# Four-sequence transformer with attention, feed-forward, expert adapter and conditional norms

A Trainium2 kernel in raw Bass, and a series of changes to it. Each change is traced through the code, then its result is given.

The kernel lays its work on a tick line: eight attentions of 64 units each, with dense stages (norms, projections, feed-forwards, an expert adapter) planned beside them by `at` into `EVENTS`. Each engine's queue walks the ticks in order. PE computes scores, transposes and matmuls; DVE takes the maxima and ACT the exponentials, and the two share PSUM copies and dense epilogues; Pool handles masks and residual terms; the sync queue moves most of the data. Queries and keys are split into three bf16 parts held in slices of `gT`, sent to DRAM and loaded back stacked, and `gT` also holds the feed-forward hidden rows. Counting semaphores such as `parts_out`, `lo_done`, `ff_done` and `wo_done` order producers, readers and buffer reuse.

## The inputs

The reference program's inputs, by name, type and shape:

~~~text
x: float32 [4, 512, 256]
condB_gatescore: float32 [4]
itok_B_0_15: int32 [4]
itok_B_0_7: int32 [4]
itok_B_34_63: int32 [4]
fside_Bx16xSxS_0: float32 [4, 16, 512, 512]
mask_Bx1xSxS_bk0: bool [4, 1, 512, 512]
L0_cond_Wq: float32 [256, 256]
L0_cond_bq: float32 [256]
L0_cond_Wk: float32 [256, 256]
L0_cond_bk: float32 [256]
L0_cond_Wv: float32 [256, 256]
L0_cond_bv: float32 [256]
L0_cond_Wo: float32 [256, 256]
L0_cond_bo: float32 [256]
L0_cond_W1: float32 [256, 1024]
L0_cond_b1: float32 [1024]
L0_cond_W2: float32 [1024, 256]
L0_cond_b2: float32 [256]
L0_cond_gamma1: float32 [256]
L0_cond_beta1: float32 [256]
L0_cond_gamma2: float32 [256]
L0_cond_beta2: float32 [256]
L1_cond_down_W: float32 [64, 256]
L1_cond_down_b: float32 [64]
L1_cond_up_W: float32 [256, 64]
L1_cond_up_b: float32 [256]
L1_cond_expert_W: float32 [16, 64, 64]
L1_cond_expert_b: float32 [16, 64]
L1_cond_domain_emb: float32 [16, 64]
L1_cond_ln_gamma: float32 [256]
L1_cond_ln_beta: float32 [256]
L2_cond_Wi: float32 [8, 256, 1024]
L2_cond_bi: float32 [8, 1024]
L2_cond_Wo: float32 [8, 1024, 256]
L2_cond_bo: float32 [8, 256]
L2_cond_gamma: float32 [8, 256]
L2_cond_beta: float32 [8, 256]
L3_cond_W_ada: float32 [256, 512]
L3_cond_b_ada: float32 [512]
L3_cond_Wq: float32 [256, 256]
L3_cond_bq: float32 [256]
L3_cond_Wk: float32 [256, 256]
L3_cond_bk: float32 [256]
L3_cond_Wv: float32 [256, 256]
L3_cond_bv: float32 [256]
L3_cond_Wo: float32 [256, 256]
L3_cond_bo: float32 [256]
L3_cond_W1: float32 [256, 1024]
L3_cond_b1: float32 [1024]
L3_cond_W2: float32 [1024, 256]
L3_cond_b2: float32 [256]
L3_cond_g2: float32 [256]
L3_cond_beta2: float32 [256]
~~~

## The kernel

This version passes the check below. Parts that the changes do not touch are left out, as marked.

~~~python
from contextlib import ExitStack
import concourse.bass as bass
from concourse import mybir
P = 128
B, S, D, F = 4, 512, 256, 1024
H, DH = 16, 16
NT = S // P
ND = D // P
NF = F // P
A = 64
E16, E8 = 16, 8
GH = 4
HH = H // 2
UNITS = H * NT
QUADS = UNITS // GH
BATCH = 4 * GH
BATCHES = UNITS // BATCH
PT_RING = 8
ROW_RING = 32
BIAS_RING = 6
NEG = -1e30
PARTS_Q = 5
PARTS_K = 3
STACK = [(0, 2, 0, 0), (2, 3, 1, 0), (5, 3, 2, 0)]
ALU = mybir.AluOpType
ACT = mybir.ActivationFunctionType
AX_X = mybir.AxisListType.X
# ... lines 28 to 31 left out
TWO_PI = 6.283185307179586
PI_HI = 6.28125
PI_MID = round((TWO_PI - PI_HI) * 2 ** 23) / 2 ** 23
PI_LO = TWO_PI - PI_HI - PI_MID
PI_LIMIT = 3.1415925
ROUND = 12582912.0
RSQRT_MAGIC = 1597463007.0
ATTENTIONS = [(0, 0), (1, 0), (2, 0), (0, 1), (3, 0), (1, 1), (2, 1), (3, 1)]
ATT = {sl: a for a, sl in enumerate(ATTENTIONS)}
ALL_UNITS = UNITS * len(ATTENTIONS)
BIASED = {a: n for n, a in enumerate(a for a, (_, l) in enumerate(ATTENTIONS) if l == 1)}
TURN_LAG = 2
ACT_LAG = 3
BIAS_AT = 3
VEC_LAG = 3
SUM_AT = 17
VALUES_AT = 8
SPREAD_AT = 21
SPREAD_COPY_AT = 22
NORM_AT = 23
EVENTS = []
SLOTS = 4
RSQRT_STEPS = 4 + 3 * 3
def at(tick, engine, step, *args):
    EVENTS.append((tick, engine, step, args))
def plan_norm(t, s, k):
    for i in range(2):
        at(t + i, "v", "stats", s, k, i)
    for i in range(RSQRT_STEPS):
        at(t + 2 + i // SLOTS, f"v{i % SLOTS}", "rsqrt", s, k, i)
    for i in range(2):
        if k in (3, 4, 5):
            at(t + 3 + i, "v", "apply", s, k, i)
            at(t + 5 + i, "v", "apply_late", s, k, i)
        else:
            at(t + 5, "v", "apply", s, k, i)
    if k == 1:
        at(t + 6, "p", "res_l0", s)
    if k == 6:
        at(t + 6, "p", "res_l3", s)
def plan_turn(t, s, k):
    at(t, "pe", "turn_tokens", s, k)
    at(t + 1, "v", "feature_half", s, k)
    at(t + 1, "a", "feature_half", s, k)
def plan_qkv(t, s, l):
    for c in range(2):
        for i in (2 * c, 2 * c + 1):
            u = t + 6 * c
            at(u + i % 2, "pe", "qk", s, l, i)
            at(u + 1, "a", "hi", s, l, i)
            at(u + 2, "v", "rest", s, l, i)
            at(u + 3, "a", "mid", s, l, i)
            at(u + 4, "v", "lo", s, l, i)
            at(u + 4, "sp", "parts", s, l, i)
    at(t + 2, "pe", "v", s, l, 0)
    at(t + 3, "v", "v", s, l, 0)
    at(t + 4, "pe", "v", s, l, 1)
    at(t + 5, "v", "v", s, l, 1)
def plan_ffn(t, s, f):
    for j, (dt, da) in enumerate(zip((0, 0, 1, 3, 4, 5, 7, 8), (1, 1, 1, 5, 5, 5, 8, 8))):
        at(t + dt, "pe", "hidden", s, f, j)
        at(t + da, "a", "gelu", s, f, j)
    for i in range(NT):
        at(t + 9 + i, "pe", "ff_out", s, f, i)
    at(t + 11, "v", "ff_add", s, f, 0)
    at(t + 13, "v", "ff_add", s, f, 1)
def plan_out(t, s, l):
    for i in range(2):
        at(t + i, "pe", "project", s, l, i)
        at(t + i + 1, "v", "residual", s, l, i)
def qkv0(t, s):
    plan_turn(t, s, 0)
    plan_qkv(t + 3, s, 0)
def block0(t, s):
    plan_turn(t, s, 1)
    plan_ffn(t + 3, s, 0)
    t += 17
    at(t, "pe", "turn_expert", s)
    plan_turn(t, s, 2)
    at(t + 1, "v", "expert", s)
    at(t + 3, "pe", "down", s)
    at(t + 3, "a", "down", s)
    at(t + 5, "pe", "expert", s)
    at(t + 5, "a", "expert", s)
    at(t + 6, "pe", "up", s)
    at(t + 6, "v", "up_add", s, 0)
    at(t + 7, "v", "up_add", s, 1)
def block2(t, s):
    plan_turn(t, s, 3)
    at(t + 1, "p", "res_l2", s)
    plan_ffn(t + 3, s, 1)
def qkv3(t, s):
    plan_turn(t, s, 4)
    plan_qkv(t + 3, s, 1)
def block3(t, s):
    plan_turn(t, s, 5)
    plan_ffn(t + 3, s, 2)
    at(t + 17, "a", "store", s)
def norm(k):
    return lambda t, s: plan_norm(t, s, k)
STACKS_AT = [(-6, 5)] + [(-28, 4)] * 2 + [(-7, 4)] + [(-28, 4)] * 3 + [(-7, 4)]
BESIDE = [
    [(0, norm(0), 1), (6, qkv0, 1), (24, norm(0), 2)],
    [(11, qkv0, 2), (12, norm(1), 0), (23, block0, 0), (48, norm(3), 0), (55, block2, 0), (72, norm(4), 0)],
    [(21, block0, 1), (15, norm(1), 1), (22, norm(5), 0), (46, qkv3, 0), (47, norm(3), 1), (58, block2, 1),
     (54, norm(0), 3), (76, norm(4), 1)],
    [(15, qkv0, 3), (19, norm(1), 2), (27, block0, 2), (28, norm(5), 1), (52, norm(3), 2)],
    [(11, qkv3, 1), (12, norm(6), 0), (23, block2, 2), (40, block3, 0), (41, norm(4), 2), (48, norm(5), 2)],
    [(11, qkv3, 2), (12, norm(1), 3), (23, block0, 3), (48, norm(3), 3)],
    [(11, block2, 3), (12, norm(6), 1), (28, block3, 1), (29, norm(4), 3), (36, norm(5), 3), (45, qkv3, 3)],
    [(9, norm(6), 2), (15, block3, 2)],
    [(9, norm(6), 3), (15, block3, 3)],
]
OUTPUT_AT = [None, 8, 8, 12, 8, 8, 8, 8, 8]
for _a, (_s, _l) in enumerate(ATTENTIONS):
    for _c, _t in enumerate(STACKS_AT[_a]):
        at(UNITS * _a + _t, "a" if _a + _c == 0 else "sp", "stack", _s, _l, _c)
plan_norm(-20, 0, 0)
at(-14, "v", "setup_scale")
qkv0(-14, 0)
at(10, "v", "setup_angles")
at(10, "a", "setup_sin")
at(20, "v", "setup_silu")
at(21, "pe", "setup")
at(22, "v", "setup_weights")
for _a, _stages in enumerate(BESIDE):
    if _a:
        plan_out(UNITS * _a + OUTPUT_AT[_a], *ATTENTIONS[_a - 1])
    for _t, _plan, _s in _stages:
        _plan(UNITS * _a + _t, _s)
def last_tick(engine, step, *args):
    return max(t for t, e, st, a in EVENTS if e == engine and st == step and a[:len(args)] == args)
def first_tick(engine, step, *args):
    return min(t for t, e, st, a in EVENTS if e == engine and st == step and a[:len(args)] == args)
# ... lines 166 to 182 left out
LAST = max(e[0] for e in EVENTS)
FIRST = min(e[0] for e in EVENTS)
def dense_steps(engine):
    steps = {}
    for t, e, step, args in EVENTS:
        if e == engine:
            steps.setdefault(t, []).append((step, args))
    return steps
def order(engine, step, key):
    found = sorted(((t, n, key(args)) for n, (t, e, st, args) in enumerate(EVENTS) if e == engine and st == step),
                   key=lambda x: x[:2])
    out = {}
    for _, _, k in found:
        out.setdefault(k, len(out))
    return out
TURN = order("pe", "turn_tokens", lambda a: a)
NTH = {(s, k): sum(1 for x in TURN if x[1] == k and TURN[x] < n) for (s, k), n in TURN.items()}
FFN = order("pe", "hidden", lambda a: a[:2])
QKV = order("pe", "qk", lambda a: a[:2])
OUTP = order("pe", "project", lambda a: a[:2])
QKV_BEFORE = {sf: sum(1 for t, e, st, a in EVENTS if e == "pe" and st == "qk" and a[2] == 0 and t < t0)
              for t0, sf in sorted((t, a[:2]) for t, e, st, a in EVENTS if e == "pe" and st == "hidden" and a[2] == 0)}
ADAPT = order("pe", "down", lambda a: a[0])
assert QKV == ATT and OUTP == ATT and all(ADAPT[s] == s for s in range(B))
V_LOAD = {"stats": 8, "rsqrt": 2, "apply": 9, "apply_late": 9, "feature_half": 7, "rest": 8, "lo": 8, "v": 8, "residual": 14,
          "ff_add": 12, "expert": 3, "up_add": 7}
A_LOAD = {"feature_half": 7, "hi": 7, "mid": 7, "gelu": 10, "down": 20, "expert": 6}
def copy_sides():
    load = {}
    for t, e, step, _ in EVENTS:
        kind = "v" if e[0] == "v" else e
        cost = {"v": V_LOAD, "a": A_LOAD}.get(kind, {}).get(step, 0)
        load[kind, t] = load.get((kind, t), 0) + cost
    sides, v, a = [], 0.0, 0.0
    for U in range(ALL_UNITS):
        t = U + VEC_LAG
        n = 4 if ATTENTIONS[min(t, ALL_UNITS - 1) // UNITS][1] else (min(t, ALL_UNITS - 1) // (2 * GH) % NT + 1)
        biased = ATTENTIONS[min(t, ALL_UNITS - 1) // UNITS][1]
        v = 0.75 * v + (8 if biased else 1 + 1.4 * n) + sum(load.get(("v", t + d), 0) for d in (-1, 0)) / 2
        a = 0.75 * a + (9 if biased else 4 + 1.3 * n) + sum(load.get(("a", t + d), 0) for d in (-1, 0)) / 2
        side = a < v
        if side:
            a += 0.5 + 1.4 * n
        else:
            v += 0.8 + 1.5 * n
        sides.append(side)
    return sides
ON_ACT = copy_sides()
COPIES_A = [sum(ON_ACT[:U]) for U in range(ALL_UNITS + 1)]
LOADS_A = 12
LOADS_B = 9 + 2 * 4 + 6 + 3 + 4 + 1
EXPERT_LOADS = 3
ROW_LOADS = 5
BIAS_PAIRS = UNITS // 2 * len(BIASED)
def build(nc, T, out):
    with ExitStack() as ctx:
        def sb(name, shape, dt=F32):
            return ctx.enter_context(nc.sbuf_tensor(name, shape, dt))
        def sem(name):
            return ctx.enter_context(nc.semaphore(name))
# ... lines 243 to 275 left out
        pT = sb("pT", [P, PT_RING, NT, P])
        gT = sb("gT", [P, NF, S])
        bias = sb("bias", [P, BIAS_RING, 2, S])
        prob = sb("prob", [P, 3, S])
        mrow = sb("mrow", [P, ROW_RING])
        rsum = sb("rsum", [P, ROW_RING])
        rinv = sb("rinv", [P, BATCH])
        rwide = sb("rwide", [P, 2, P])
        negmask = sb("negmask", [P, NT, S], BF16)
        maskraw = sb("maskraw", [P, 2, S], U8)
        spread = sb("spread", [P, 2 * P])
        ctxn = sb("ctxn", [P, ND, S])
        parts = [gT[:, 0:6, :].rearrange("p n t -> p (n t)").bitcast(BF16)[:, 3 * S * i:3 * S * (i + 1)]
                 .rearrange("p (n t) -> p n t", t=S) for i in range(4)]
        rest = [gT[:, 6 + i, :] for i in range(2)]
        aT = gT[0:A, 0, :]
        eT = sb("eT", [A + 1, S])
        stats = sb("stats", [P, NT, 6])
        mv = sb("mv", [P, NT, 2])
        rstd = sb("rstd", [P, NT])
# ... lines 296 to 305 left out
        q_dram = nc.dram_tensor("q_parts", (H, PARTS_Q, DH, S), BF16).ap()
        k_dram = nc.dram_tensor("k_parts", (H, PARTS_K, DH, S), BF16).ap()
        ada_dram = nc.dram_tensor("ada_rows", (B, 2 * D), F32).ap()
        bank = [ctx.enter_context(nc.psum_tensor(f"bank{i}", [P, S], F32)) for i in range(8)]
# ... lines 310 to 366 left out
        def unit(U):
            a, u = divmod(U, UNITS)
            l = ATTENTIONS[a][1]
            c, t, e, j = u // (2 * NT * GH), u // (2 * GH) % NT, u // GH % 2, u % GH
            return a, l, c, t, e, j, HH * c + 2 * j + e, (t + 1) * P if l == 0 else S
        def bias_pair(U):
            return (BIASED[U // UNITS] * UNITS + U % UNITS) // 2
        def prob_of(U):
            _, l, _, _, _, _, _, n = unit(U)
            return prob[:, U % 3, 0:n] if l == 0 else bias[:, bias_pair(U) % BIAS_RING, U % 2, :]
        def res_count(s, layer):
            name, n = {0: ("res_l0", 2), 2: ("res_l2", 1), 3: ("res_l3", 1)}[layer]
            total = 0
            for _, _, step, args in sorted((t, i, st, a) for i, (t, e, st, a) in enumerate(EVENTS)
                                           if e == "p" and st.startswith("res")):
                total += NT * (2 if step == "res_l0" else 1)
                if step == name and args[0] == s:
                    return total
        def load_bias(eng, n):
            a = [x for x in BIASED if BIASED[x] == n // (UNITS // 2)][0]
            _, _, _, t, _, _, hd, _ = unit(UNITS * a + n % (UNITS // 2) * 2)
            src = T["fside_Bx16xSxS_0"][ATTENTIONS[a][0], hd:hd + 3:2, t * P:(t + 1) * P, :]
            eng.dma_start(bias[:, n % BIAS_RING, :, :], src.rearrange("h p k -> p h k")).then_inc(bias_in[n % BIAS_RING], 16)
        def stack(eng, s, l, c):
            a, hs = ATT[s, l], slice(c * HH, (c + 1) * HH)
            eng.wait_ge(parts_out[2 * c], 16 * PARTS_Q * (a + 1))
            eng.wait_ge(parts_out[2 * c + 1], 16 * PARTS_K * (a + 1))
            if a:
                eng.wait_ge(s_psum, UNITS * (a - 1) + UNITS // 2 * (c + 1))
            for r, k, q0, k0 in STACK:
                rows = slice(r * DH, (r + k) * DH)
                eng.dma_start(qs[rows, hs, :],
                              q_dram[hs, q0:q0 + k].rearrange("h p d t -> (p d) h t")).then_inc(stack_in[c], 16)
                eng.dma_start(ks[rows, hs, :],
                              k_dram[hs, k0:k0 + k].rearrange("h p d t -> (p d) h t")).then_inc(stack_in[c], 16)
        @block.sync
        def _(sp):
            sp.dma_start(xy[0][:], T["x"][0].rearrange("(t p) d -> p t d", p=P)).then_inc(x_in[0], 16)
            sp.dma_start(norm_w[0][:, 0:2], T["L0_cond_gamma1"].rearrange("(c p) -> p c", p=P)).then_inc(load_a, 16)
            sp.dma_start(norm_w[0][:, 2:4], T["L0_cond_beta1"].rearrange("(c p) -> p c", p=P)).then_inc(load_a, 16)
# ... lines 407 to 415 left out
            for s in range(1, B):
                sp.dma_start(xy[s][:], T["x"][s].rearrange("(t p) d -> p t d", p=P)).then_inc(x_in[s], 16)
            def ffn_source(s, f, part):
                if f == 1:
                    e8 = sp.value_load(idx[0:1, B + s:B + s + 1], min_val=0, max_val=E8 - 1)
                    return T["L2_cond_Wi" if part == 1 else "L2_cond_Wo"][bass.ds(e8, 1)].rearrange("a d f -> (a d) f")
                return T[f"L{0 if f == 0 else 3}_cond_W{part}"]
            def load_w1(s, f):
                n = FFN[s, f]
                if n:
                    sp.wait_ge(f1_psum, NF * n)
                sp.dma_start(w1[:], ffn_source(s, f, 1).rearrange("(c p) n -> p c n", p=P)).then_inc(w1_in, 16)
            def load_w2(s, f):
                n = FFN[s, f]
                if n:
                    sp.wait_ge(f2_psum, 2 * n)
                sp.dma_start(w2[:], ffn_source(s, f, 2).rearrange("(c p) n -> p c n", p=P)).then_inc(w2_in, 16)
            def parts_to_dram(s, l, i):
                a, c, is_k = ATT[s, l], i // 2, i % 2
                hs = slice(c * HH, (c + 1) * HH)
                if a:
                    sp.wait_ge(stack_in[c], 96 * a)
                sp.wait_ge(lo_done, 4 * a + i + 1)
                dram, n = (k_dram, PARTS_K) if is_k else (q_dram, PARTS_Q)
                for j in range(n):
                    sp.dma_start(dram[hs, j].rearrange("h d t -> h (d t)"),
                                 parts[i][:, j % 3, :]).then_inc(parts_out[i], 16)
            def bias_first():
                sp.wait_ge(setup_v, SETUP_V)
                for n in range(BIAS_RING):
                    load_bias(sp, n)
            def expert(s):
                if s:
                    sp.wait_ge(ad_act, 2 * s)
                e16 = sp.value_load(idx[0:1, s:s + 1], min_val=0, max_val=E16 - 1)
                sp.dma_start(exp_w[:], T["L1_cond_expert_W"][bass.ds(e16, 1)].rearrange("a o i -> (a o) i")).then_inc(expert_in, 16)
                sp.dma_start(exp_b[:, 0:1], T["L1_cond_expert_b"][bass.ds(e16, 1)].rearrange("a o -> o a")).then_inc(expert_in, 16)
                sp.dma_start(exp_b[:, 1:2], T["L1_cond_domain_emb"][bass.ds(e16, 1)].rearrange("a o -> o a")).then_inc(expert_in, 16)
            def rows(s):
                if s:
                    sp.wait_ge(hT_a, TURN[s - 1, 4] + 1)
# ... lines 457 to 460 left out
                sp.dma_start(b1[1][:], T["L2_cond_bi"][bass.ds(e8, 1)].rearrange("a (j p) -> p (a j)", p=P)).then_inc(rows_in, 16)
                for j, name in enumerate(["L2_cond_bo", "L2_cond_gamma", "L2_cond_beta"]):
                    sp.dma_start(l2row[:, j, :], T[name][bass.ds(e8, 1)].rearrange("a d -> (a d)").partition_broadcast(P)).then_inc(rows_in, 16)
                sp.dma_start(ada[:], ada_dram[s].partition_broadcast(P)).then_inc(rows_in, 16)
            steps = dense_steps("sp")
            do = {"parts": parts_to_dram, "stack": lambda s, l, c: stack(sp, s, l, c), "w1": load_w1, "w2": load_w2,
                  "expert": expert, "rows": rows, "bias_first": bias_first}
            sp.wait_ge(load_a, 16 * LOADS_A)
            for U in range(FIRST, LAST + 1):
                V = U - BIAS_AT
                if 0 <= V < ALL_UNITS and V % 2 == 1 and V // UNITS in BIASED and bias_pair(V) + BIAS_RING < BIAS_PAIRS:
                    sp.wait_ge(pt_psum, V + 1)
                    load_bias(sp, bias_pair(V) + BIAS_RING)
                for step, args in steps.get(U, []):
                    do[step](*args)
        @block.gpsimd
        def _(pool):
            n_const = [0]
            def const(ins):
                n_const[0] += 1
                ins.then_inc(consts, 1)
                pool.wait_ge(consts, n_const[0])
# ... lines 483 to 486 left out
            def late(dst, src):
                pool.dma_start(dst, src).then_inc(load_b, 16)
# ... lines 489 to 527 left out
            pool.wait_ge(setup_p, 1)
            pool.tensor_scalar(wq[1][:], wq[1][:], 0.25, None, ALU.mult).then_inc(setup_p, 1)
            pool.wait_ge(setup_p, 2)
            pool.tensor_scalar(bqk[1][:, 0:4:2], bqk[1][:, 0:4:2], 0.25, None, ALU.mult).then_inc(setup_p, 1)
            pool.wait_ge(setup_p, 3)
            pool.wait_ge(setup_v, SETUP_ADA)
            pool.dma_start(ada_dram, ada4).then_inc(ada_out, 16)
            pooled = [0]
            def res(ins):
                pooled[0] += 1
                ins.then_inc(res_pool, 1)
            def res_landed():
                pool.wait_ge(res_pool, pooled[0])
            def res_l0(s):
                pool.wait_ge(tok[1], NT * NTH[s, 1] + NT)
                for t in range(NT):
                    res(pool.tensor_tensor(x1[:, t, :], x1[:, t, :], xy[s][:, t, :], ALU.subtract))
                res_landed()
                for t in range(NT):
                    res(pool.tensor_tensor(x1[:, t, :], x1[:, t, :], b2[0][:], ALU.add))
                res_landed()
            def res_l2(s):
                pool.wait_ge(rows_in, 16 * ROW_LOADS * (s + 1))
                pool.wait_ge(t_psum, TURN[s, 3] + 1)
                for t in range(NT):
                    res(pool.tensor_tensor(xy[s][:, t, :], xy[s][:, t, :], l2row[:, 0, :], ALU.add))
                res_landed()
            def res_l3(s):
                pool.wait_ge(tok[5], NT * NTH[s, 5] + NT)
                for t in range(NT):
                    res(pool.tensor_tensor(xy[s][:, t, :], xy[s][:, t, :], b2[1][:], ALU.add))
                res_landed()
            def mask_load(m):
                pool.dma_start(maskraw[:, m % 2, :],
                               T["mask_Bx1xSxS_bk0"][m // NT, 0, m % NT * P:(m % NT + 1) * P, :]).then_inc(mask_in[m % 2], 16)
            def mask_term(m):
                pool.wait_ge(mask_in[m % 2], 16 * (m // 2 + 1))
                for keys in (slice(0, PIECE), slice(PIECE, S)):
                    pool.tensor_scalar(negmask[:, m % NT, keys], maskraw[:, m % 2, keys], NEG, None, ALU.mult).then_inc(mask_neg, 1)
                pool.wait_ge(mask_neg, 2 * (m + 1))
                if m + 2 < NT * B:
                    mask_load(m + 2)
            def mask_pair(n, t):
                pool.wait_ge(bias_in[n % BIAS_RING], 16 * (n // BIAS_RING + 1))
                for i in range(PIECES):
                    keys = slice(i % 2 * PIECE, (i % 2 + 1) * PIECE)
                    b_n = bias[:, n % BIAS_RING, i // 2, keys]
                    pool.tensor_tensor(b_n, b_n, negmask[:, t, keys], ALU.add).then_inc(masked, 1)
                pool.wait_ge(masked, PIECES * (n + 1))
# ... lines 577 to 579 left out
            for U in range(FIRST, LAST + 1):
                V = U + MASK_AHEAD
# ... lines 582 to 589 left out
        def _(act):
# ... lines 591 to 601 left out
            def copy(U):
                a, l, c, t, e, j, hd, n = unit(U)
                act.wait_ge(pt_psum, U + 1)
                if U >= PT_RING:
                    act.wait_ge(ctx_psum, (U - PT_RING) // GH + 1)
                act.activation(pT[:, U % PT_RING, 0:n // P, :],
                               turn_bank[U % 2][:, 0:n].rearrange("p (k q) -> p k q", q=P),
                               ACT.Identity).then_inc(pt_a, 1)
            def spread_copy(p):
                act.wait_ge(spread_psum, p + 1)
                if p:
                    act.wait_ge(ctx_norm, p)
                act.activation(spread[:], ctx_bank[:, 2 * P:4 * P], ACT.Identity).then_inc(spread_done, 1)
            def feature_half(s, k):
                act.wait_ge(t_psum, TURN[s, k] + 1)
                w = {0: 0, 1: 1, 5: 2}.get(k)
                if w is None:
                    act.activation(hT[:, 0, :], dense_bank[0][:], ACT.Identity).then_inc(hT_a, 1)
                else:
                    act.activation(hT[:, 0, :], dense_bank[0][:], ACT.Identity, scale=norm_w[w][:, 0:1],
                                   bias=norm_w[w][:, 2:3]).then_inc(hT_a, 1)
            def hi(s, l, i):
                a = ATT[s, l]
                act.wait_ge(qk_psum, 4 * a + i + 1)
                if a:
                    act.wait_ge(parts_out[i], 16 * (PARTS_K if i % 2 else PARTS_Q) * a)
                act.activation(parts[i][:, 0, :], dense_bank[QK_BANK[i]][:], ACT.Identity,
                               bias=bqk[l][:, i:i + 1]).then_inc(hi_done, 1)
            def mid(s, l, i):
                act.wait_ge(rest_done, 4 * ATT[s, l] + i + 1)
                act.activation(parts[i][:, 1, :], rest[i % 2], ACT.Identity).then_inc(mid_done, 1)
            def gelu(s, f, j):
                n = FFN[s, f]
                if j == 0:
                    for i in range(4):
                        act.wait_ge(parts_out[i], 16 * (PARTS_K if i % 2 else PARTS_Q) * QKV_BEFORE[s, f])
                if f == 1 and j == 0:
                    act.wait_ge(rows_in, 16 * ROW_LOADS * (s + 1))
                act.wait_ge(f1_psum, NF * n + j + 1)
                act.activation(gT[:, j, :], dense_bank[FF_BANK[j]][:], ACT.Gelu_apprx_sigmoid if f == 2 else ACT.Gelu,
                               bias=b1[f][:, j:j + 1]).then_inc(g_done, 1)
            def down(s):
                act.wait_ge(ad_psum, 5 * ADAPT[s] + 2)
                act.activation(aT, dense_bank[0][0:A, :], ACT.Gelu, bias=down_b[:]).then_inc(ad_act, 1)
            def expert(s):
                act.wait_ge(ad_psum, 5 * ADAPT[s] + 3)
                act.wait_ge(ad_wt, 2 * ADAPT[s] + 2)
                act.activation(eT[0:A, :], dense_bank[1][0:A, :], ACT.Identity, bias=exp_b[:, 2:3]).then_inc(ad_act, 1)
            def store(s):
                act.wait_ge(ff_done, 2 * FFN[s, 2] + 2)
                act.dma_start(out[s].rearrange("(t p) d -> p t d", p=P), xy[s][:]).then_inc(stored, 16)
            def setup_sin():
                act.wait_ge(setup_v, SETUP_ANGLES)
                act.activation(sin_t[:, 14:16, :], sin_t[:, 12:14, :], ACT.Sin).then_inc(setup_a, 1)
                act.wait_ge(setup_a, 1)
                act.activation(sin_t[:, 16:18, :], sin_t[:, 14:16, :], ACT.Exp, scale=-1.0).then_inc(setup_a, 1)
            steps = dense_steps("a")
            do = {"feature_half": feature_half, "stack": lambda s, l, c: stack(act, s, l, c), "hi": hi, "mid": mid, "gelu": gelu, "down": down, "expert": expert,
                  "store": store, "setup_sin": setup_sin}
            act.wait_ge(load_a, 16 * LOADS_A)
            act.wait_ge(setup_v, SETUP_SCALE)
            for U in range(FIRST, max(LAST + 1, ALL_UNITS + NORM_AT)):
                V = U - ACT_LAG
                if 0 <= V < ALL_UNITS and ON_ACT[V]:
                    copy(V)
                if 0 <= U < ALL_UNITS:
                    exponentials(U)
                V = U - SPREAD_COPY_AT
                if 0 <= V < ALL_UNITS and V % BATCH == 0:
                    spread_copy(V // BATCH)
                if U == 16:
                    act.wait_ge(load_b, 16 * LOADS_B)
                    act.wait_ge(setup_p, 3)
                for step, args in steps.get(U, []):
                    do[step](*args)
            act.wait_ge(stored, 16 * B)
        @block.vector
        def _(v):
            n_setup = [0]
            def step(ins):
                n_setup[0] += 1
                ins.then_inc(setup_v, 1)
                v.wait_ge(setup_v, n_setup[0])
            count = [0]
            def link(ins):
                count[0] += 1
                ins.then_inc(vec, 1)
                v.wait_ge(vec, count[0])
            r = lambda i: sin_t[:, i, :]
            def setup_scale():
                v.wait_ge(load_a, 16 * LOADS_A)
                step(v.tensor_scalar(wq[0][:], wq[0][:], 0.25, None, ALU.mult))
                step(v.tensor_scalar(bqk[0][:, 0:4:2], bqk[0][:, 0:4:2], 0.25, None, ALU.mult))
                assert n_setup[0] == SETUP_SCALE
# ... lines 696 to 714 left out
            def setup_silu():
                v.wait_ge(setup_a, 2)
                step(v.tensor_scalar(sin_t[:, 18:20, :], sin_t[:, 16:18, :], 1.0, None, ALU.add))
                step(v.reciprocal(sin_t[:, 20:22, :], sin_t[:, 18:20, :]))
                step(v.tensor_tensor(sin_t[:, 22:24, :], sin_t[:, 20:22, :], sin_t[:, 14:16, :], ALU.mult))
                assert n_setup[0] == SETUP_SILU
            def setup_weights():
                v.wait_ge(setup_t, 3)
                step(v.tensor_tensor(ada4, dense_bank[0][0:B, :], b_ada, ALU.add))
                step(v.tensor_scalar(ada4[:, 0:D], ada4[:, 0:D], 1.0, None, ALU.add))
                assert n_setup[0] == SETUP_ADA
                step(v.tensor_copy(down_t[:], dense_bank[1][:, 0:ND * A].rearrange("p (c a) -> p c a", a=A)))
                step(v.tensor_copy(up_t[0:A, :], dense_bank[2][0:A, 0:D]))
                assert n_setup[0] == SETUP_V
            def state(s, k):
                return x1 if k == 1 else xy[s]
            def stats_of(s, k, i):
                if k == 0:
                    v.wait_ge(x_in[s], 16)
                for t in (2 * i, 2 * i + 1):
                    count[0] += 1
                    v.bn_stats(stats[:, t, :], state(s, k)[:, t, :]).then_inc(vec, 1)
            chain = [0]
            def rsqrt(s, k, i):
                var, bits, guess, sq = nwt[:, 0, :], nwt[:, 1, :], rstd[:], nwt[:, 2, :]
                v.wait_ge(vec, chain[0] if i else count[0])
# ... lines 741 to 762 left out
            def norm_rows(k):
                return {3: (ln1[:, 0, :], ln1[:, 1, :]), 4: (l2row[:, 1, :], l2row[:, 2, :]),
                        5: (ada[:, 0:D], ada[:, D:2 * D])}[k]
            def apply(s, k, i):
                v.wait_ge(vec, chain[0])
                if k in (0, 1, 6):
                    for t in (2 * i, 2 * i + 1):
                        v.tensor_scalar(h[:, t, :], state(s, k)[:, t, :], mv[:, t, 0:1], rstd[:, t:t + 1],
                                        ALU.subtract, ALU.mult).then_inc(tok[min(k, 5)], 1)
                else:
                    y = xy[s]
                    if k == 4:
                        v.wait_ge(rows_in, 16 * ROW_LOADS * (s + 1))
                    for t in (2 * i, 2 * i + 1):
                        count[0] += 1
                        v.scalar_tensor_tensor(out=y[:, t, :], in0=y[:, t, :], scalar=mv[:, t, 0:1], in1=norm_rows(k)[0],
                                               op0=ALU.subtract, op1=ALU.mult).then_inc(vec, 1)
            def apply_late(s, k, i):
                y = xy[s]
                v.wait_ge(vec, count[0])
# ... lines 783 to 790 left out
                if k == 4:
                    v.wait_ge(vec, count[0])
            def feature_half(s, k):
                v.wait_ge(t_psum, TURN[s, k] + 1)
                w = {0: 0, 1: 1, 5: 2}.get(k)
                if w is None:
                    v.tensor_copy(hT[:, 1, :], dense_bank[1][:]).then_inc(hT_v, 1)
                else:
                    v.tensor_scalar(hT[:, 1, :], dense_bank[1][:], norm_w[w][:, 1:2], norm_w[w][:, 3:4],
                                    ALU.mult, ALU.add).then_inc(hT_v, 1)
            def rest_of(s, l, i):
                v.wait_ge(hi_done, 4 * ATT[s, l] + i + 1)
                v.scalar_tensor_tensor(out=rest[i % 2], in0=dense_bank[QK_BANK[i]][:], scalar=bqk[l][:, i:i + 1],
                                       in1=parts[i][:, 0, :], op0=ALU.add, op1=ALU.subtract).then_inc(rest_done, 1)
            def lo(s, l, i):
                v.wait_ge(mid_done, 4 * ATT[s, l] + i + 1)
                v.tensor_tensor(parts[i][:, 2, :], rest[i % 2], parts[i][:, 1, :],
                                ALU.subtract).then_inc(lo_done, 1)
            def values_out(s, l, i):
                a = ATT[s, l]
                if a < 2:
                    v.wait_ge(consts, CONSTS)
                v.wait_ge(v_psum, 2 * a + i + 1)
                for t in (2 * i, 2 * i + 1):
                    v.tensor_tensor(va[a % 2][:, t, :, 0:3:2, :],
                                    dense_bank[V_BANK[i]][:, (t % 2) * D:(t % 2 + 1) * D].rearrange("p (h e d) -> p h e d", e=2, d=DH),
                                    bv[l][:].rearrange("p (h e d) -> p h e d", e=2, d=DH), ALU.add).then_inc(v_done, 1)
            def pairs(psum):
                return psum[:].rearrange("p (t d) -> p t d", d=D)
            def residual(s, l, i):
                v.wait_ge(wo_psum, 2 * ATT[s, l] + i + 1)
                tt = slice(2 * i, 2 * i + 2)
                dst = xy[s] if l else x1
                link(v.tensor_tensor(dst[:, tt, :], pairs(dense_bank[i]), xy[s][:, tt, :], ALU.add))
                v.tensor_tensor(dst[:, tt, :], dst[:, tt, :], bo[l][:].unsqueeze(1).broadcast_to([P, 2, D]),
                                ALU.add).then_inc(wo_done, 1)
                v.wait_ge(wo_done, 2 * ATT[s, l] + i + 1)
            def ff_add(s, f, i):
                n, tt = FFN[s, f], slice(2 * i, 2 * i + 2)
                if i == 0:
# ... lines 831 to 833 left out
                dst = xy[s] if f else x1
                v.tensor_tensor(dst[:, tt, :], psum, dst[:, tt, :], ALU.add).then_inc(ff_done, 1)
                v.wait_ge(ff_done, 2 * n + i + 1)
                if f == 0:
                    for t in (2 * i, 2 * i + 1):
                        v.scalar_tensor_tensor(out=xy[s][:, t, :], in0=x1[:, t, :], scalar=gate[:, s:s + 1],
                                               in1=xy[s][:, t, :], op0=ALU.mult, op1=ALU.add).then_inc(tok[2], 1)
                        v.wait_ge(tok[2], NT * NTH[s, 2] + t + 1)
            def expert(s):
                v.wait_ge(ad_psum, 5 * ADAPT[s] + 1)
                v.tensor_copy(exp_wt[:], dense_bank[2][0:A, 0:A]).then_inc(ad_wt, 1)
                v.wait_ge(expert_in, 16 * EXPERT_LOADS * (s + 1))
                v.tensor_tensor(exp_b[:, 2:3], exp_b[:, 0:1], exp_b[:, 1:2], ALU.add).then_inc(ad_wt, 1)
            def up_add(s, i):
                v.wait_ge(ad_psum, 5 * ADAPT[s] + 4 + i)
                tt = slice(2 * i, 2 * i + 2)
                v.tensor_tensor(xy[s][:, tt, :], pairs(dense_bank[UP_BANK[i]]), xy[s][:, tt, :], ALU.add).then_inc(up_done, 1)
                v.wait_ge(up_done, 2 * ADAPT[s] + i + 1)
            def maxima(U):
                a, l, c, t, e, j, hd, n = unit(U)
                m = mrow[:, U % ROW_RING:U % ROW_RING + 1]
                if l == 0:
                    v.wait_ge(s_psum, U + 1)
                    v.tensor_reduce(m, score_bank[U % 2][:, 0:n], AX_X, ALU.max, negate=True).then_inc(max_done, 1)
                else:
                    if j % 2 == 0:
                        v.wait_ge(masked, PIECES * (bias_pair(U) + 1))
                    v.wait_ge(s_psum, U + 1)
                    v.tensor_tensor_reduce(out=prob_of(U), in0=score_bank[U % 2][:], in1=prob_of(U), scale=-1.0,
                                           scalar=3e38, op0=ALU.add, op1=ALU.min, accum_out=m).then_inc(max_done, 1)
            def copy(U):
                a, l, c, t, e, j, hd, n = unit(U)
                v.wait_ge(pt_psum, U + 1)
                if U >= PT_RING:
                    v.wait_ge(ctx_psum, (U - PT_RING) // GH + 1)
                v.tensor_copy(pT[:, U % PT_RING, 0:n // P, :],
                              turn_bank[U % 2][:, 0:n].rearrange("p (k q) -> p k q", q=P)).then_inc(pt_v, 1)
# ... lines 871 to 879 left out
            def normalize(p):
                a, b = divmod(p, BATCHES)
                c, t = b // 2, b % 2 * 2
                if b == 0 and a:
                    v.wait_ge(wo_psum, 2 * a)
                v.wait_ge(spread_done, p + 1)
                v.tensor_tensor(ctxn[:, c, t * P:(t + 2) * P], ctx_bank[:, 0:2 * P], spread[:], ALU.mult).then_inc(ctx_norm, 1)
# ... lines 887 to 892 left out
            def slot(i, U):
                for name, args in small[i].get(U, []):
                    do[name](*args)
            for U in range(FIRST, max(LAST + 1, ALL_UNITS + NORM_AT + 1)):
                slot(0, U)
                V = U - VEC_LAG
# ... lines 899 to 904 left out
                V = U - SUM_AT
                if 0 <= V < ALL_UNITS and V % BATCH == 0:
                    invert(V // BATCH)
                V = U - NORM_AT
# ... lines 909 to 916 left out
        def _(pe):
            def dense_banks_free(upto):
                if upto["qkv"]:
                    pe.wait_ge(v_done, 4 * upto["qkv"])
                    pe.wait_ge(rest_done, 4 * upto["qkv"])
                if upto["ffn"]:
                    pe.wait_ge(ff_done, 2 * upto["ffn"])
                if upto["out"]:
                    pe.wait_ge(wo_done, 2 * upto["out"])
# ... lines 926 to 940 left out
            def hT_ready(s, k):
                pe.wait_ge(hT_a, TURN[s, k] + 1)
                pe.wait_ge(hT_v, TURN[s, k] + 1)
            def qk(s, l, i):
# ... lines 945 to 953 left out
                if i == 3:
                    pe.wait_ge(rest_done, 4 * ATT[s, l] + 1)
                w, c0 = (wk[l] if i % 2 else wq[l]), (i // 2) * P
                for c in range(ND):
# ... lines 958 to 961 left out
            def v_rows(s, l, i):
                if i:
                    pe.wait_ge(rest_done, 4 * ATT[s, l] + 2)
                for t in (2 * i, 2 * i + 1):
                    for c in range(ND):
                        mm = pe.matmul(dense_bank[V_BANK[i]][:, (t % 2) * D:(t % 2 + 1) * D], hT[:, c, t * P:(t + 1) * P],
                                       wv[l][:, c, :], start=c == 0, stop=c == ND - 1)
                mm.then_inc(v_psum, 1)
# ... lines 970 to 980 left out
            def hidden(s, f, j):
                n = FFN[s, f]
                if j == 0:
                    hT_ready(s, (1, 3, 5)[f])
                    pe.wait_ge(w1_in, 16 * (n + 1))
                if j >= 3:
                    pe.wait_ge(g_done, NF * n + j - 2)
                for c in range(ND):
                    mm = pe.matmul(dense_bank[FF_BANK[j]][:], w1[:, c, j * P:(j + 1) * P], hT[:, c, :],
                                   start=c == 0, stop=c == ND - 1)
                mm.then_inc(f1_psum, 1)
            def ff_out(s, f, t):
                n = FFN[s, f]
                if t == 0:
                    pe.wait_ge(w2_in, 16 * (n + 1))
                for j in range(NF):
                    if t == 0 and j in (0, 6, 7):
                        pe.wait_ge(g_done, NF * n + max(6, j + 1))
                    mm = pe.matmul(dense_bank[FF_OUT_BANK[t // 2]][:, (t % 2) * D:(t % 2 + 1) * D],
                                   gT[:, j, t * P:(t + 1) * P], w2[:, j, :], start=j == 0, stop=j == NF - 1)
                if t % 2:
                    mm.then_inc(f2_psum, 1)
                if t == NT - 1:
                    issued["ffn"] += 1
            def turn_expert(s):
                pe.wait_ge(expert_in, 16 * EXPERT_LOADS * (s + 1))
                pe.wait_ge(ff_done, 2 * FFN[s, 0] + 2)
                pe.transpose(dense_bank[2][0:A, 0:A], exp_w[:], ident[0:A, 0:A]).then_inc(ad_psum, 1)
            def down(s):
                hT_ready(s, 2)
                if not ADAPT[s]:
                    pe.wait_ge(setup_v, SETUP_V)
                for c in range(ND):
                    mm = pe.matmul(dense_bank[0][0:A, :], down_t[:, c, :], hT[:, c, :], start=c == 0, stop=c == ND - 1)
                mm.then_inc(ad_psum, 1)
            def expert(s):
                pe.wait_ge(ad_act, 2 * ADAPT[s] + 1)
                pe.wait_ge(ad_wt, 2 * ADAPT[s] + 1)
                pe.matmul(dense_bank[1][0:A, :], exp_wt[:], aT, start=True, stop=True).then_inc(ad_psum, 1)
# ... lines 1020 to 1051 left out
            def copied(U):
                pe.wait_ge(pt_v, U - COPIES_A[U])
                if COPIES_A[U]:
                    pe.wait_ge(pt_a, COPIES_A[U])
            def turn(U):
                a, l, c, t, e, j, hd, n = unit(U)
                pe.wait_ge(p_done, U + 1)
                if U >= 2:
                    copied(U - 1)
                for k in range(n // P):
                    mm = pe.transpose(turn_bank[U % 2][:, k * P:(k + 1) * P], prob_of(U)[:, k * P:(k + 1) * P], ident[:])
                mm.then_inc(pt_psum, 1)
            def values(w):
# ... lines 1065 to 1068 left out
                if GH * w % BATCH == 0 and w:
                    pe.wait_ge(ctx_norm, GH * w // BATCH)
                for k in range(n // P):
                    for j in range(GH):
# ... lines 1073 to 1077 left out
            def spread_sums(p):
                pe.wait_ge(inv_done, p + 1)
                if p:
                    pe.wait_ge(spread_done, p)
                for w in range(2):
                    mm = pe.transpose(ctx_bank[:, (2 + w) * P:(3 + w) * P], rwide[:, w, :], ident[:])
                mm.then_inc(spread_psum, 1)
# ... lines 1085 to 1088 left out
            for U in range(FIRST, max(LAST + 1, ALL_UNITS + NORM_AT + 1)):
# ... lines 1090 to 1093 left out
                V = U - TURN_LAG
                if 0 <= V < ALL_UNITS:
                    turn(V)
                V = U - VALUES_AT
                if 0 <= V < ALL_UNITS and V % GH == 0:
                    values(V // GH)
                V = U - SPREAD_AT
# ... lines 1101 to 1104 left out
QK_BANK = (2, 0, 1, 2)
V_BANK = (1, 0)
FF_BANK = (2, 0, 1, 2, 0, 1, 2, 0)
FF_OUT_BANK = (1, 2)
UP_BANK = (2, 0)
MASK_AHEAD = 4
PIECES = 4
PIECE = S // 2
CONST_IDENT = 2
CONSTS = CONST_IDENT + 7
SETUP_SCALE = 2
SETUP_ANGLES = SETUP_SCALE + 5 + 2 + 2 * 8
SETUP_SILU = SETUP_ANGLES + 3
SETUP_ADA = SETUP_SILU + 2
SETUP_V = SETUP_ADA + 2
_NAMES = ["x", "condB_gatescore", "itok_B_0_15", "itok_B_0_7", "itok_B_34_63", "fside_Bx16xSxS_0", "mask_Bx1xSxS_bk0"]
# ... lines 1121 to 1124 left out
def kernel(**inputs):
# ... lines 1126 to 1134 left out
    T = {n: nc.dram_tensor("in_" + n, a.shape, mybir.dt.from_np(a.dtype), kind="ExternalInput").ap()
         for n, a in arrays.items()}
    out = nc.dram_tensor("out_0", (B, S, D), F32, kind="ExternalOutput").ap()
# ... lines 1138 to 1141 left out
~~~

## The check

Each version is built for the chip and then run in the instruction-level simulator with its race detector on. The run must end, and the outputs must be finite and agree with the reference within bounds. A version can fail by a data race (a PSUM bank conflict among them), a semaphore race, a deadlock, NaN or inf, wrong values, a read of memory that it has not written, or a refusal by the build. The simulator fills memory that was never written with NaN and refuses most reads of bytes that still belong to an earlier tile.

## Change 1, to the kernel above

~~~diff
--- before.py
+++ after.py
@@ -129,20 +129,19 @@
     at(t + 17, "a", "store", s)
 def norm(k):
     return lambda t, s: plan_norm(t, s, k)
-STACKS_AT = [(-6, 5)] + [(-28, 4)] * 2 + [(-7, 4)] + [(-28, 4)] * 3 + [(-7, 4)]
+STACKS_AT = [(-6, 5)] + [(-28, 4)] * 2 + [(-20, 4)] + [(-28, 4)] * 3 + [(-20, 4)]
 BESIDE = [
     [(0, norm(0), 1), (6, qkv0, 1), (24, norm(0), 2)],
-    [(11, qkv0, 2), (12, norm(1), 0), (23, block0, 0), (48, norm(3), 0), (55, block2, 0), (72, norm(4), 0)],
-    [(21, block0, 1), (15, norm(1), 1), (22, norm(5), 0), (46, qkv3, 0), (47, norm(3), 1), (58, block2, 1),
-     (54, norm(0), 3), (76, norm(4), 1)],
-    [(15, qkv0, 3), (19, norm(1), 2), (27, block0, 2), (28, norm(5), 1), (52, norm(3), 2)],
+    [(11, qkv0, 2), (12, norm(1), 0), (23, block0, 0), (48, norm(3), 0), (55, block2, 0)],
+    [(8, norm(4), 0), (15, norm(5), 0), (22, norm(1), 1), (23, qkv3, 0), (35, block0, 1), (42, norm(0), 3), (60, norm(3), 1)],
+    [(3, block2, 1), (20, norm(4), 1), (23, qkv0, 3), (27, norm(1), 2), (34, norm(5), 1), (36, block0, 2), (61, norm(3), 2)],
     [(11, qkv3, 1), (12, norm(6), 0), (23, block2, 2), (40, block3, 0), (41, norm(4), 2), (48, norm(5), 2)],
-    [(11, qkv3, 2), (12, norm(1), 3), (23, block0, 3), (48, norm(3), 3)],
-    [(11, block2, 3), (12, norm(6), 1), (28, block3, 1), (29, norm(4), 3), (36, norm(5), 3), (45, qkv3, 3)],
+    [(11, qkv3, 2), (12, norm(1), 3), (23, block0, 3), (48, norm(3), 3), (55, block2, 3)],
+    [(9, norm(4), 3), (16, norm(5), 3), (23, norm(6), 1), (24, qkv3, 3), (36, block3, 1)],
     [(9, norm(6), 2), (15, block3, 2)],
     [(9, norm(6), 3), (15, block3, 3)],
 ]
-OUTPUT_AT = [None, 8, 8, 12, 8, 8, 8, 8, 8]
+OUTPUT_AT = [None, 8, 8, 20, 8, 8, 8, 8, 8]
 for _a, (_s, _l) in enumerate(ATTENTIONS):
     for _c, _t in enumerate(STACKS_AT[_a]):
         at(UNITS * _a + _t, "a" if _a + _c == 0 else "sp", "stack", _s, _l, _c)
@@ -623,9 +622,12 @@
             def hi(s, l, i):
                 a = ATT[s, l]
                 act.wait_ge(qk_psum, 4 * a + i + 1)
-                if a:
-                    act.wait_ge(parts_out[i], 16 * (PARTS_K if i % 2 else PARTS_Q) * a)
-                act.activation(parts[i][:, 0, :], dense_bank[QK_BANK[i]][:], ACT.Identity,
+                n = PARTS_K if i % 2 else PARTS_Q
+                if i >= 2:
+                    act.wait_ge(parts_out[i - 2], 16 * n * (a + 1))
+                elif a:
+                    act.wait_ge(parts_out[i + 2], 16 * n * a)
+                act.activation(parts[i % 2][:, 0, :], dense_bank[QK_BANK[i]][:], ACT.Identity,
                                bias=bqk[l][:, i:i + 1]).then_inc(hi_done, 1)
             def mid(s, l, i):
                 act.wait_ge(rest_done, 4 * ATT[s, l] + i + 1)
~~~

The change reorders the dense stages in `BESIDE`, `STACKS_AT` and `OUTPUT_AT`, and makes `hi` write `parts[i % 2]` after waiting on `parts_out` of the other half. Two things are to be checked: whether each stage in the new order follows the steps that produce its inputs, and whether `rest_of`, `lo` and `parts_to_dram` read the same `parts` slice that `hi` writes for every `i`.

Each attention spans 64 ticks. `block2` for sequence 0 starts at 64 + 55 = 119 and its second `ff_add` is at 135; `norm(4)` starts at 136, `norm(5)` runs from 143 to 149, and `qkv3` turns at 151. `block2` for sequence 1 starts at 195, its last `ff_add` is at 211, and `project` follows at 192 + 20 = 212. These stages follow their inputs.

`qkv0(-14, 0)` starts its `plan_qkv` at tick -11. For `i` = 0 and 1, `i % 2` equals `i`, so all users agree. For `i` = 2, `hi` at tick -4 waits for `parts_out[0]` to reach 80 and writes `parts[0][:, 0, :]`. At tick -3 `rest_of` passes `hi_done` 3 and takes `in1=parts[2][:, 0, :]`.

`parts` still has four slices of 1,536 bf16 elements, so `parts[2]` begins at row 3 of `gT`. The first two slices fill rows 0 to 2, and `rest` uses rows 6 and 7. `gelu` reaches row 3 only at tick 95. DVE therefore reads bytes of `gT` that hold nothing yet.

Verdict: it reads memory that it has not written, or goes out of bounds.

Result: the version read memory that it had not written, or went out of bounds.

~~~text
RuntimeError: Attempt to read data for sbuf tensor gT (id: 56) accessed memory that's uninitialized
~~~

## Change 2, to the kernel above

~~~diff
--- before.py
+++ after.py
@@ -204,30 +204,8 @@
               for t0, sf in sorted((t, a[:2]) for t, e, st, a in EVENTS if e == "pe" and st == "hidden" and a[2] == 0)}
 ADAPT = order("pe", "down", lambda a: a[0])
 assert QKV == ATT and OUTP == ATT and all(ADAPT[s] == s for s in range(B))
-V_LOAD = {"stats": 8, "rsqrt": 2, "apply": 9, "apply_late": 9, "feature_half": 7, "rest": 8, "lo": 8, "v": 8, "residual": 14,
-          "ff_add": 12, "expert": 3, "up_add": 7}
-A_LOAD = {"feature_half": 7, "hi": 7, "mid": 7, "gelu": 10, "down": 20, "expert": 6}
-def copy_sides():
-    load = {}
-    for t, e, step, _ in EVENTS:
-        kind = "v" if e[0] == "v" else e
-        cost = {"v": V_LOAD, "a": A_LOAD}.get(kind, {}).get(step, 0)
-        load[kind, t] = load.get((kind, t), 0) + cost
-    sides, v, a = [], 0.0, 0.0
-    for U in range(ALL_UNITS):
-        t = U + VEC_LAG
-        n = 4 if ATTENTIONS[min(t, ALL_UNITS - 1) // UNITS][1] else (min(t, ALL_UNITS - 1) // (2 * GH) % NT + 1)
-        biased = ATTENTIONS[min(t, ALL_UNITS - 1) // UNITS][1]
-        v = 0.75 * v + (8 if biased else 1 + 1.4 * n) + sum(load.get(("v", t + d), 0) for d in (-1, 0)) / 2
-        a = 0.75 * a + (9 if biased else 4 + 1.3 * n) + sum(load.get(("a", t + d), 0) for d in (-1, 0)) / 2
-        side = a < v
-        if side:
-            a += 0.5 + 1.4 * n
-        else:
-            v += 0.8 + 1.5 * n
-        sides.append(side)
-    return sides
-ON_ACT = copy_sides()
+_gelus = {t for t, e, st, a in EVENTS if st == "gelu"}
+ON_ACT = [U % 2 == 1 and not {U + ACT_LAG - 1, U + ACT_LAG - 2} & _gelus for U in range(ALL_UNITS)]
 COPIES_A = [sum(ON_ACT[:U]) for U in range(ALL_UNITS + 1)]
 LOADS_A = 12
 LOADS_B = 9 + 2 * 4 + 6 + 3 + 4 + 1
@@ -285,8 +263,8 @@
         maskraw = sb("maskraw", [P, 2, S], U8)
         spread = sb("spread", [P, 2 * P])
         ctxn = sb("ctxn", [P, ND, S])
-        parts = [gT[:, 0:6, :].rearrange("p n t -> p (n t)").bitcast(BF16)[:, 3 * S * i:3 * S * (i + 1)]
-                 .rearrange("p (n t) -> p n t", t=S) for i in range(4)]
+        parts = [gT[:, 0:3, :].rearrange("p n t -> p (n t)").bitcast(BF16)[:, 3 * S * i:3 * S * (i + 1)]
+                 .rearrange("p (n t) -> p n t", t=S) for i in range(2)]
         rest = [gT[:, 6 + i, :] for i in range(2)]
         aT = gT[0:A, 0, :]
         eT = sb("eT", [A + 1, S])
@@ -439,7 +417,7 @@
                 dram, n = (k_dram, PARTS_K) if is_k else (q_dram, PARTS_Q)
                 for j in range(n):
                     sp.dma_start(dram[hs, j].rearrange("h d t -> h (d t)"),
-                                 parts[i][:, j % 3, :]).then_inc(parts_out[i], 16)
+                                 parts[i % 2][:, j % 3, :]).then_inc(parts_out[i], 16)
             def bias_first():
                 sp.wait_ge(setup_v, SETUP_V)
                 for n in range(BIAS_RING):
@@ -473,6 +451,7 @@
                     load_bias(sp, bias_pair(V) + BIAS_RING)
                 for step, args in steps.get(U, []):
                     do[step](*args)
+            sp.wait_ge(stored, 16 * B)
         @block.gpsimd
         def _(pool):
             n_const = [0]
@@ -623,17 +602,20 @@
             def hi(s, l, i):
                 a = ATT[s, l]
                 act.wait_ge(qk_psum, 4 * a + i + 1)
-                if a:
-                    act.wait_ge(parts_out[i], 16 * (PARTS_K if i % 2 else PARTS_Q) * a)
-                act.activation(parts[i][:, 0, :], dense_bank[QK_BANK[i]][:], ACT.Identity,
+                n = PARTS_K if i % 2 else PARTS_Q
+                if i >= 2:
+                    act.wait_ge(parts_out[i - 2], 16 * n * (a + 1))
+                elif a:
+                    act.wait_ge(parts_out[i + 2], 16 * n * a)
+                act.activation(parts[i % 2][:, 0, :], dense_bank[QK_BANK[i]][:], ACT.Identity,
                                bias=bqk[l][:, i:i + 1]).then_inc(hi_done, 1)
             def mid(s, l, i):
                 act.wait_ge(rest_done, 4 * ATT[s, l] + i + 1)
-                act.activation(parts[i][:, 1, :], rest[i % 2], ACT.Identity).then_inc(mid_done, 1)
+                act.activation(parts[i % 2][:, 1, :], rest[i % 2], ACT.Identity).then_inc(mid_done, 1)
             def gelu(s, f, j):
                 n = FFN[s, f]
                 if j == 0:
-                    for i in range(4):
+                    for i in (2, 3):
                         act.wait_ge(parts_out[i], 16 * (PARTS_K if i % 2 else PARTS_Q) * QKV_BEFORE[s, f])
                 if f == 1 and j == 0:
                     act.wait_ge(rows_in, 16 * ROW_LOADS * (s + 1))
@@ -801,10 +783,10 @@
             def rest_of(s, l, i):
                 v.wait_ge(hi_done, 4 * ATT[s, l] + i + 1)
                 v.scalar_tensor_tensor(out=rest[i % 2], in0=dense_bank[QK_BANK[i]][:], scalar=bqk[l][:, i:i + 1],
-                                       in1=parts[i][:, 0, :], op0=ALU.add, op1=ALU.subtract).then_inc(rest_done, 1)
+                                       in1=parts[i % 2][:, 0, :], op0=ALU.add, op1=ALU.subtract).then_inc(rest_done, 1)
             def lo(s, l, i):
                 v.wait_ge(mid_done, 4 * ATT[s, l] + i + 1)
-                v.tensor_tensor(parts[i][:, 2, :], rest[i % 2], parts[i][:, 1, :],
+                v.tensor_tensor(parts[i % 2][:, 2, :], rest[i % 2], parts[i % 2][:, 1, :],
                                 ALU.subtract).then_inc(lo_done, 1)
             def values_out(s, l, i):
                 a = ATT[s, l]
~~~

The change replaces `copy_sides` with an alternating rule for `ON_ACT`, cuts `parts` from four buffers to two, and adds a final wait on `stored` in the sync queue. Two things are to be checked: whether `hi`'s waits on `parts_out` cover every earlier read of the buffer it overwrites, and whether `gelu`'s waits on `parts_out[2]` and `parts_out[3]` cover all reads of `gT` as `parts`.

Slice `i % 2` now serves `i` and `i + 2`. Per attention `parts_to_dram` adds 5 × 16 = 80 to `parts_out[i]` for queries and 3 × 16 = 48 for keys. `hi` for `i` = 2 and 3 waits for 80(a + 1) and 48(a + 1) on `parts_out[0]` and `parts_out[1]`; for `i` = 0 and 1 it waits for 80a and 48a on `parts_out[2]` and `parts_out[3]`. These are full totals, so every DMA read has landed. The DVE reads came earlier: each send waits for `lo_done`, `lo` for `mid_done`, `mid` for `rest_done`. The awaited sends are planned at t + 4 and `hi` for the second half at t + 7, so no wait points forward.

The first `hidden` is at tick 90, after `qk` starts at -11, 9 and 78, so `QKV_BEFORE` is 3. `gelu` waits for 240 on `parts_out[2]` and 144 on `parts_out[3]`. The sends of `i` = 0 and 1 were awaited by `hi` at tick 85, earlier in the same ACT queue. `lo`'s reads of `rest` precede the awaited sends. Four stores bring `stored` to 64, exactly `16 * B`. `copied` takes its counts from `COPIES_A`, which is rebuilt from the new `ON_ACT`, so its waits follow the moved copies.

Verdict: it passes the check.

Result: the version passed the check.

## Change 3, on top of change 2

~~~diff
--- before.py
+++ after.py
@@ -88,13 +88,13 @@
     at(t + 4, "pe", "v", s, l, 1)
     at(t + 5, "v", "v", s, l, 1)
 def plan_ffn(t, s, f):
-    for j, (dt, da) in enumerate(zip((0, 0, 1, 3, 4, 5, 7, 8), (1, 1, 1, 5, 5, 5, 8, 8))):
+    for j, (dt, da) in enumerate(zip((0, 1, 2, 4, 5, 6, 8, 9), (3, 3, 3, 7, 7, 7, 10, 10))):
         at(t + dt, "pe", "hidden", s, f, j)
         at(t + da, "a", "gelu", s, f, j)
-    for i in range(NT):
-        at(t + 9 + i, "pe", "ff_out", s, f, i)
-    at(t + 11, "v", "ff_add", s, f, 0)
-    at(t + 13, "v", "ff_add", s, f, 1)
+    for i in range(2 * NT):
+        at(t + 11 + i, "pe", "ff_out", s, f, i // 2, i % 2)
+    at(t + 15, "v", "ff_add", s, f, 0)
+    at(t + 19, "v", "ff_add", s, f, 1)
 def plan_out(t, s, l):
     for i in range(2):
         at(t + i, "pe", "project", s, l, i)
@@ -105,7 +105,7 @@
 def block0(t, s):
     plan_turn(t, s, 1)
     plan_ffn(t + 3, s, 0)
-    t += 17
+    t += 23
     at(t, "pe", "turn_expert", s)
     plan_turn(t, s, 2)
     at(t + 1, "v", "expert", s)
@@ -126,7 +126,7 @@
 def block3(t, s):
     plan_turn(t, s, 5)
     plan_ffn(t + 3, s, 2)
-    at(t + 17, "a", "store", s)
+    at(t + 23, "sp", "store", s)
 def norm(k):
     return lambda t, s: plan_norm(t, s, k)
 STACKS_AT = [(-6, 5)] + [(-28, 4)] * 2 + [(-7, 4)] + [(-28, 4)] * 3 + [(-7, 4)]
@@ -418,6 +418,9 @@
                 for j in range(n):
                     sp.dma_start(dram[hs, j].rearrange("h d t -> h (d t)"),
                                  parts[i % 2][:, j % 3, :]).then_inc(parts_out[i], 16)
+            def store(s):
+                sp.wait_ge(ff_done, 2 * FFN[s, 2] + 2)
+                sp.dma_start(out[s].rearrange("(t p) d -> p t d", p=P), xy[s][:]).then_inc(stored, 16)
             def bias_first():
                 sp.wait_ge(setup_v, SETUP_V)
                 for n in range(BIAS_RING):
@@ -442,7 +445,7 @@
                 sp.dma_start(ada[:], ada_dram[s].partition_broadcast(P)).then_inc(rows_in, 16)
             steps = dense_steps("sp")
             do = {"parts": parts_to_dram, "stack": lambda s, l, c: stack(sp, s, l, c), "w1": load_w1, "w2": load_w2,
-                  "expert": expert, "rows": rows, "bias_first": bias_first}
+                  "expert": expert, "rows": rows, "bias_first": bias_first, "store": store}
             sp.wait_ge(load_a, 16 * LOADS_A)
             for U in range(FIRST, LAST + 1):
                 V = U - BIAS_AT
@@ -629,9 +632,6 @@
                 act.wait_ge(ad_psum, 5 * ADAPT[s] + 3)
                 act.wait_ge(ad_wt, 2 * ADAPT[s] + 2)
                 act.activation(eT[0:A, :], dense_bank[1][0:A, :], ACT.Identity, bias=exp_b[:, 2:3]).then_inc(ad_act, 1)
-            def store(s):
-                act.wait_ge(ff_done, 2 * FFN[s, 2] + 2)
-                act.dma_start(out[s].rearrange("(t p) d -> p t d", p=P), xy[s][:]).then_inc(stored, 16)
             def setup_sin():
                 act.wait_ge(setup_v, SETUP_ANGLES)
                 act.activation(sin_t[:, 14:16, :], sin_t[:, 12:14, :], ACT.Sin).then_inc(setup_a, 1)
@@ -639,7 +639,7 @@
                 act.activation(sin_t[:, 16:18, :], sin_t[:, 14:16, :], ACT.Exp, scale=-1.0).then_inc(setup_a, 1)
             steps = dense_steps("a")
             do = {"feature_half": feature_half, "stack": lambda s, l, c: stack(act, s, l, c), "hi": hi, "mid": mid, "gelu": gelu, "down": down, "expert": expert,
-                  "store": store, "setup_sin": setup_sin}
+                  "setup_sin": setup_sin}
             act.wait_ge(load_a, 16 * LOADS_A)
             act.wait_ge(setup_v, SETUP_SCALE)
             for U in range(FIRST, max(LAST + 1, ALL_UNITS + NORM_AT)):
@@ -656,7 +656,6 @@
                     act.wait_ge(setup_p, 3)
                 for step, args in steps.get(U, []):
                     do[step](*args)
-            act.wait_ge(stored, 16 * B)
         @block.vector
         def _(v):
             n_setup = [0]
@@ -971,18 +970,19 @@
                     mm = pe.matmul(dense_bank[FF_BANK[j]][:], w1[:, c, j * P:(j + 1) * P], hT[:, c, :],
                                    start=c == 0, stop=c == ND - 1)
                 mm.then_inc(f1_psum, 1)
-            def ff_out(s, f, t):
+            def ff_out(s, f, t, part):
                 n = FFN[s, f]
-                if t == 0:
+                if t == 0 and part == 0:
                     pe.wait_ge(w2_in, 16 * (n + 1))
-                for j in range(NF):
-                    if t == 0 and j in (0, 6, 7):
-                        pe.wait_ge(g_done, NF * n + max(6, j + 1))
+                    pe.wait_ge(g_done, NF * n + 6)
+                for j in range(NF // 2 * part, NF // 2 * (part + 1)):
+                    if t == 0 and j in (6, 7):
+                        pe.wait_ge(g_done, NF * n + j + 1)
                     mm = pe.matmul(dense_bank[FF_OUT_BANK[t // 2]][:, (t % 2) * D:(t % 2 + 1) * D],
                                    gT[:, j, t * P:(t + 1) * P], w2[:, j, :], start=j == 0, stop=j == NF - 1)
-                if t % 2:
+                if part and t % 2:
                     mm.then_inc(f2_psum, 1)
-                if t == NT - 1:
+                if part and t == NT - 1:
                     issued["ffn"] += 1
             def turn_expert(s):
                 pe.wait_ge(expert_in, 16 * EXPERT_LOADS * (s + 1))
~~~

The change lengthens `plan_ffn` and `block0`, splits each `ff_out` into two halves, and moves `store` to the sync queue, with `BESIDE` and `OUTPUT_AT` as before. Two things are to be checked: whether each `norm` still starts after the `ff_add` or `up_add` that completes its input, and whether `project` leaves `dense_bank[1]` alone until `ff_add` has read it.

`block0` for sequence 0 starts at 64 + 23 = 87. With `t += 23` its adapter starts at 110, so `up_add` runs at ticks 116 and 117. `norm(3)` for that sequence still starts at 64 + 48 = 112: `stats` at 112 and 113, `apply` at 115 and 116, `apply_late` at 117 and 118. The norm measures `xy[0]` before the adapter's sum is added.

At tick 116 `apply(0, 3, 1)` rewrites token tiles 2 and 3 of `xy[0]` in place and increments `vec`. At tick 117 `up_add(0, 1)` reads those tiles after waiting only for `ad_psum`, which counts PE work. After its first step `rsqrt` waits for `chain[0]`, its own chain; the next wait for `count[0]` belongs to `apply_late`, which at tick 117 comes after `up_add`, since `BESIDE` lists `block0` before `norm(3)`. The Trainium skill's VectorE page says that the DRAIN between DVE instructions does not make a same-engine read after write safe. The read races the write, and the statistics are wrong as well.

A second risk lies later. `ff_out` fills `dense_bank[1]` for `block2` at ticks 133 to 136 and `ff_add` follows at 137, while `project` issues its second half at 137 for `residual` to read from that bank. `issued["ffn"]` rises only at 140. Tick 117 is met first.

Verdict: it fails with a data race.

Result: the version failed with a data race.

~~~text
RaceCondition: Single-core race (core 0)
READ(xy0) without proper synchronization with prior op WRITE(xy0) which is DVE instruction #401, but this READ is only synchronized with DVE instructions through #400.
Prior Instruction I-5327 : DVE TensorScalarPtr wait:S[vec]>=110 out=[dt.float32@xy0_set+512:[[1024, 128], [1, 256]]] in=[dt.float32@xy0_set+512:[[1024, 128], [1, 256]], dt.float32@mv_set+4:[[8, 128], [1, 1]], dt.float32@ln1_set:[[512, 128], [1, 256]]] op0=AluOpType.subtract reverse0=False op1=AluOpType.mult reverse1=False apply_transpose=False is_tensor_scalar_addr=False is_scalar_tensor_tensor=True is_tensor_tensor_scan=False negate_second_output=False  update:S[vec]++1
[cut]
~~~
